# A change to a kernel

A Trainium2 kernel in Tile for eight cores. Each change is traced through the code before it is run; then its result is given, and at the end why.

## The inputs

From the reference program:

~~~python
kernel_name = 'mk_conv_seq_d2_conv_nchw128_84f03d'
~~~

The reference program's inputs, by name, type and shape, before any split over the cores:

~~~text
x: bfloat16 [4, 128, 64, 64]
L0_conv_norm_w: bfloat16 [128]
L0_conv_norm_b: bfloat16 [128]
L0_conv_qkv_w: bfloat16 [384, 128]
L0_conv_qkv_b: bfloat16 [384]
L0_conv_proj_w: bfloat16 [128, 128]
L0_conv_proj_b: bfloat16 [128]
L1_conv_w1: bfloat16 [128, 128, 3, 3]
L1_conv_alpha1: bfloat16 [1]
L1_conv_gamma1: bfloat16 [128]
L1_conv_beta1: bfloat16 [128]
L1_conv_w2: bfloat16 [128, 128, 3, 3]
L1_conv_alpha2: bfloat16 [1]
L1_conv_gamma2: bfloat16 [128]
L1_conv_beta2: bfloat16 [128]
~~~

## The kernel

This version passes the check below.

~~~python
import numpy as np
import concourse.bass as bass
from concourse import mybir
from concourse.kernels.custom_comms.operand import get_peer_info
from concourse.libnrt import PhysicalAddress, logical_to_physical_core_id
F32 = mybir.dt.float32
BF16 = mybir.dt.bfloat16
ACTF = mybir.ActivationFunctionType
ALU = mybir.AluOpType
NCHUNK = 4
CH = 512
NKB = 32
DV = 3072
EPS = 1e-5
GROUPS8 = [list(range(8))]
def input_shard_spec():
    return {"x": (("core_a", "core_b"), None, None, None)}
def _consts(nc):
    p = np.arange(128)
    ident = np.eye(128, dtype=np.float32)
    grp = (p[:, None] // 16 == p[None, :] // 16).astype(np.float32) / 16.0
    sel = np.zeros((128, 3), np.float32)
    for r in range(8):
        sel[2 * r, 0] = -0.125
        sel[2 * r + 1, 1] = 0.125
        sel[2 * r, 2] = 0.125
    allc = np.concatenate([ident, grp, sel], axis=1)
    return nc.inline_tensor(allc, name="const_pack")
def kernel(tc, ins, outs):
    nc = tc.nc
    x = ins["x"]
    out = outs[0]
    V, S, T, G = nc.vector, nc.scalar, nc.tensor, nc.gpsimd
    const_d = _consts(nc)
    mk_d = nc.inline_tensor(np.tile(np.array([[0.0, 1.0], [1.0, 0.0]], np.float32)[:, None, :], (1, 128, 1)), name="mk_tab")
    pid = nc.sync.partition_id()
    half_sp = pid % 2
    with (
        tc.sbuf_pool(name="persist", bufs=1) as pp,
        tc.sbuf_pool(name="work", bufs=2) as wp,
        tc.sbuf_pool(name="pexp", bufs=5) as ep,
        tc.psum_pool(name="ps", bufs=1) as ps,
    ):
        PE, POOL = mybir.EngineType.PE, mybir.EngineType.Pool
        xt = pp.tile([128, 4096], BF16, name="xt")
        xo = pp.tile([128, 2048], BF16, name="xo")
        xf = x[0].rearrange("c h w -> c (h w)")
        cpk = pp.tile([128, 259], F32, name="cpk")
        wqkv = pp.tile([128, 3, 128], BF16, name="wqkv")
        wproj = pp.tile([128, 128], BF16, name="wproj")
        vr = pp.tile([16, 128], BF16, name="vr")
        alr = pp.tile([1, 2], BF16, name="alr")
        mk = pp.tile([128, 2], F32, name="mk")
        w1r = pp.tile([128, 1152], BF16, name="w1r")
        w2r = pp.tile([128, 1152], BF16, name="w2r")
        def row(r, ap, eng=nc.gpsimd):
            eng.dma_start(out=vr[r : r + 1, :], in_=ap.rearrange("(o c) -> o c", o=1))
        for i in range(4):
            nc.sync.dma_start(out=xt[:, i * 1024 : (i + 1) * 1024], in_=xf[:, i * 1024 : (i + 1) * 1024])
        nc.sync.dma_start(out=cpk[:], in_=const_d[:, :])
        nc.sync.dma_start(out=wqkv[:], in_=ins["L0_conv_qkv_w"].rearrange("(t o) c -> o t c", t=3))
        row(0, ins["L0_conv_norm_w"])
        row(1, ins["L0_conv_norm_b"])
        nc.gpsimd.dma_start(out=vr[2:5, :], in_=ins["L0_conv_qkv_b"].rearrange("(t c) -> t c", t=3))
        xs = x[0, :, bass.ds(half_sp * 32, 32), :].rearrange("c h w -> c (h w)")
        nc.sync.dma_start(out=xo[:], in_=xs)
        row(5, ins["L0_conv_proj_b"])
        row(6, ins["L1_conv_gamma1"])
        row(7, ins["L1_conv_beta1"])
        row(8, ins["L1_conv_gamma2"])
        row(9, ins["L1_conv_beta2"])
        nc.gpsimd.dma_start(out=alr[:, 0:1], in_=ins["L1_conv_alpha1"].rearrange("(a o) -> a o", o=1))
        nc.gpsimd.dma_start(out=alr[:, 1:2], in_=ins["L1_conv_alpha2"].rearrange("(a o) -> a o", o=1))
        nc.sync.dma_start(out=wproj[:], in_=ins["L0_conv_proj_w"][:, :])
        nc.sync.dma_start(out=w1r[:], in_=ins["L1_conv_w1"].rearrange("o i a b -> o (i a b)"))
        nc.sync.dma_start(out=w2r[:], in_=ins["L1_conv_w2"].rearrange("o i a b -> o (i a b)"))
        nc.sync.dma_start(out=mk[:], in_=mk_d[bass.ds(half_sp, 1), :, :].rearrange("a p f -> (a p) f"))
        pidv = nc.vector.partition_id()
        partner = (pidv // 2) * 2 + (1 - pidv % 2)
        identf = cpk[:, 0:128]
        grpf = cpk[:, 128:256]
        sel = cpk[0:16, 256:259]
        warm = pp.tile([1, 2], F32, name="warm")
        V.memset(warm[:], 0.0)
        S.preload_act_table_set("natural_log_exp_and_others")
        S.activation(out=warm[:, 1:2], in_=warm[:, 0:1], func=ACTF.Exp)
        ones = pp.tile([128, 32], BF16, name="ones")
        V.memset(ones[:], 1.0)
        onesr = pp.tile([1, 128], BF16, name="onesr")
        V.memset(onesr[:], 1.0)
        wdat = pp.tile([128, 512], BF16, name="wdat")
        V.memset(wdat[:], 0.0)
        mhalf = pp.tile([128, 1], F32, name="mhalf")
        V.memset(mhalf[:], -0.5)
        ident = pp.tile([128, 128], BF16, name="ident")
        S.copy(out=ident[:], in_=identf)
        def psa(nm="sa"):
            return ps.tile([128, 2048], F32, name=nm, tag="sa")
        def psb(nm="sb"):
            return ps.tile([128, 1024], F32, name=nm, tag="sb")
        def misc(nm="misc"):
            return ps.tile([128, 512], F32, name=nm, tag="misc")
        st = pp.tile([128, 6, 6], F32, name="st")
        mea = pp.tile([128, 2], F32, name="mea")
        meb = pp.tile([128, 2], F32, name="meb")
        junk = pp.tile([128, 1024], BF16, name="junk")
        for i, s0 in enumerate((0, 512, 1024, 2560, 3072, 3584)):
            V.bn_stats(out=st[:, i, :], in_=xt[:, s0 : s0 + 512])
        S.activation(out=junk[:], in_=xt[:, 1536:2560], func=ACTF.Copy, scale=1.0 / 4096.0, accum_out=meb[:, 0:1])
        S.activation(out=junk[:], in_=xt[:, 1536:2560], func=ACTF.Square, scale=1.0 / 64.0, accum_out=meb[:, 1:2])
        V.bn_aggr(out=mea[:], in_=st[:].rearrange("p a b -> p (a b)"))
        V.scalar_tensor_tensor(out=mea[:, 1:2], in0=mea[:, 0:1], scalar=mea[:, 0:1], in1=mea[:, 1:2], op0=ALU.mult, op1=ALU.add)
        me = pp.tile([128, 2], F32, name="me")
        V.scalar_tensor_tensor(out=me[:], in0=mea[:], scalar=DV / 4096.0, in1=meb[:], op0=ALU.mult, op1=ALU.add)
        wU = pp.tile([128, 384], BF16, name="wU")
        wS = pp.tile([128, 384], BF16, name="wS")
        wpT = pp.tile([128, 128], BF16, name="wpT")
        vf = pp.tile([128, 10], F32, name="vf")
        alf = pp.tile([128, 2], F32, name="alf")
        kT = [pp.tile([128, 4096], BF16, name=f"kT{p}") for p in range(2)]
        qT = [pp.tile([128, 2048], BF16, name=f"qT{p}") for p in range(2)]
        va = pp.tile([128, NKB, 128], BF16, name="va")
        qbias = pp.tile([128, 1], F32, name="qbias")
        gs = pp.tile([128, 2], F32, name="gs")
        gBb = pp.tile([128, 1], BF16, name="gBb")
        xpad = pp.tile([128, 68, 66], BF16, name="xpad")
        h1 = pp.tile([128, 34, 66], BF16, name="h1")
        cw = [pp.tile([128, 9, 128], BF16, name=f"cw{j}") for j in range(2)]
        qbs = [pp.tile([128, 1152], BF16, name=f"wqb{j}") for j in range(2)]
        qfs = [pp.tile([128, 1152], F32, name=f"wq{j}") for j in range(2)]
        pb = pp.tile([128, 1], F32, name="pb")
        bnp = pp.tile([128, 2, 4], F32, name="bnp")
        bst = [pp.tile([128, 5, 6], F32, name=f"bst{j}") for j in range(2)]
        y1 = [pp.tile([128, 512], F32, name=f"y1_{j}") for j in range(3)]
        gat = [pp.tile([128, 8, 512], BF16, name=f"gat{k}") for k in range(4)]
        def affine_tail(nv, negmean, rs, gamma, beta):
            V.tensor_scalar_mul(out=nv[:, 4:5], in0=rs, scalar1=gamma)
            V.scalar_tensor_tensor(out=nv[:, 5:6], in0=negmean, scalar=nv[:, 4:5], in1=beta, op0=ALU.mult, op1=ALU.add)
        with tc.manual_schedule(engines={PE, POOL}):
            def keep_warm(bank, n, w=512):
                for _ in range(n):
                    T.matmul(bank[:, 0:w], lhsT=wdat[:, 0:128], rhs=wdat[:, 0:w], start=True, stop=True)
            wb = psa("warmup")
            keep_warm(wb, 20)
            mt = ps.tile([128, 1024], BF16, name="mt", tag="misc")
            for t in range(3):
                T.transpose(mt[:, t * 128 : (t + 1) * 128], wqkv[:, t, :], ident[:])
            S.copy(out=wU[:], in_=mt[:, 0:384])
            mv5 = ps.tile([128, 1024], BF16, name="mv5", tag="sb")
            T.transpose(mv5[:, 0:5], vr[0:5, :], ident[0:5, 0:5])
            V.tensor_copy(out=vf[:, 0:5], in_=mv5[:, 0:5])
            gst = ps.tile([128, 512], F32, name="gst", tag="acc")
            T.matmul(gst[:, 0:2], lhsT=grpf, rhs=me[:], start=True, stop=True)
            keep_warm(wb, 9)
            V.tensor_copy(out=gs[:], in_=gst[:, 0:2])
            nvg = pp.tile([128, 6], F32, name="nvg")
            V.scalar_tensor_tensor(out=nvg[:, 0:1], in0=gs[:, 0:1], scalar=gs[:, 0:1], in1=gs[:, 1:2], op0=ALU.mult, op1=ALU.subtract)
            V.tensor_scalar(out=nvg[:, 1:2], in0=nvg[:, 0:1], scalar1=-1.0, scalar2=0.0, op0=ALU.mult, op1=ALU.max)
            V.tensor_scalar_add(out=nvg[:, 2:3], in0=nvg[:, 1:2], scalar1=EPS)
            G.tensor_tensor(out=nvg[:, 3:4], in0=nvg[:, 2:3], in1=mhalf[:], op=ALU.pow)
            V.tensor_scalar_mul(out=nvg[:, 4:5], in0=nvg[:, 3:4], scalar1=vf[:, 0:1])
            V.tensor_scalar_mul(out=wS[:, 128:256], in0=wU[:, 128:256], scalar1=nvg[:, 4:5])
            V.tensor_scalar_mul(out=wS[:, 0:128], in0=wU[:, 0:128], scalar1=nvg[:, 4:5])
            V.scalar_tensor_tensor(out=nvg[:, 0:1], in0=gs[:, 0:1], scalar=nvg[:, 4:5], in1=vf[:, 1:2], op0=ALU.mult, op1=ALU.subtract)
            V.tensor_scalar_mul(out=gBb[:], in0=nvg[:, 0:1], scalar1=-1.0)
            V.tensor_scalar_mul(out=wS[:, 256:384], in0=wU[:, 256:384], scalar1=nvg[:, 4:5])
            for t_ in gat:
                G.memset(t_[:], 0.0)
            G.memset(xpad[:, 0:36, :], 0.0)
            G.memset(h1[:], 0.0)
            def even_odd(t_, i, o, n=2):
                return t_[:, i * 512 : (i + 1) * 512].rearrange("p (a o k) -> p a o k", a=2, o=2)[:, :, o, :]
            def make_k(i):
                m = misc()
                T.matmul(m[:], lhsT=wS[:, 128:256], rhs=xt[:, i * 512 : (i + 1) * 512], start=True, stop=True)
                V.tensor_copy(out=kT[0][:, i * 512 : (i + 1) * 512], in_=m[:])
                V.tensor_copy(out=even_odd(kT[1][64:128], i, 1), in_=even_odd(kT[0][0:64], i, 1))
                V.tensor_copy(out=even_odd(kT[1][0:64], i, 0), in_=even_odd(kT[0][64:128], i, 0))
                yield
            def make_q(i, tile=None):
                m = misc() if tile is None else tile
                cols = slice(i * 512, (i + 1) * 512)
                T.matmul(m[:, 0:512], lhsT=wS[:, 0:128], rhs=xo[:, cols], start=True, stop=True)
                V.tensor_scalar_add(out=qT[0][:, cols], in0=m[:, 0:512], scalar1=qbias[:])
                V.tensor_copy(out=qT[1][64:128, cols], in_=qT[0][0:64, cols])
                V.tensor_copy(out=qT[1][0:64, cols], in_=qT[0][64:128, cols])
                yield
            def make_v(i):
                m = misc()
                for j in range(4):
                    kb = 4 * i + j
                    T.matmul(m[:, j * 128 : (j + 1) * 128], lhsT=xt[:, kb * 128 : (kb + 1) * 128], rhs=wS[:, 256:384], start=True, stop=True)
                V.tensor_copy(out=va[:, 4 * i : 4 * i + 4, :], in_=m[:].rearrange("p (a b) -> p a b", a=4))
                yield
            def params():
                m = ps.tile([128, 1024], BF16, name="mt", tag="misc")
                T.transpose(m[:, 0:128], wproj[:], ident[:])
                T.transpose(m[:, 128:138], vr[0:10, :], ident[0:10, 0:10])
                V.tensor_copy(out=wpT[:], in_=m[:, 0:128])
                V.tensor_copy(out=vf[:, 5:10], in_=m[:, 133:138])
                yield "evac"
                m = misc()
                T.matmul(m[:, 0:1], lhsT=wU[:, 256:384], rhs=gBb[:], start=True, stop=True)
                T.matmul(m[:, 1:3], lhsT=onesr[:], rhs=alr[:], start=True, stop=True)
                vb = pp.tile([128, 1], BF16, name="vb")
                V.tensor_add(out=vb[:], in0=m[:, 0:1], in1=vf[:, 4:5])
                V.tensor_copy(out=alf[:], in_=m[:, 1:3])
                yield "evac"
                m = misc()
                T.matmul(m[:, 0:1], lhsT=wpT[:], rhs=vb[:], start=True, stop=True)
                V.tensor_add(out=pb[:], in0=m[:, 0:1], in1=vf[:, 5:6])
                V.reciprocal(out=bnp[:, :, 0], in_=alf[:])
                neg = pp.tile([128, 2], F32, name="neg")
                V.tensor_scalar_mul(out=neg[:], in0=bnp[:, :, 0], scalar1=-1.0)
                V.tensor_max(out=neg[:], in0=neg[:], in1=bnp[:, :, 0])
                V.tensor_mul(out=bnp[:, :, 1], in0=neg[:], in1=alf[:])
                V.tensor_mul(out=neg[:], in0=neg[:], in1=neg[:])
                V.tensor_scalar_mul(out=bnp[:, :, 2], in0=neg[:], scalar1=EPS)
                for j in range(2):
                    V.tensor_mul(out=bnp[:, j, 3:4], in0=bnp[:, j, 1:2], in1=vf[:, 6 + 2 * j : 7 + 2 * j])
                for j in range(2):
                    wr = (w1r, w2r)[j]
                    q = qfs[j]
                    E = G
                    E.tensor_scalar(out=q[:], in0=wr[:], scalar1=bnp[:, j, 0:1], scalar2=3.0, op0=ALU.mult, op1=ALU.min)
                    E.tensor_scalar(out=q[:], in0=q[:], scalar1=-4.0, scalar2=3072.0, op0=ALU.max, op1=ALU.add)
                    E.tensor_scalar(out=q[:], in0=q[:], scalar1=-3072.0, scalar2=12582912.0, op0=ALU.add, op1=ALU.add)
                    E.tensor_scalar(out=qbs[j][:], in0=q[:], scalar1=-12582912.0, scalar2=0.0, op0=ALU.add, op1=ALU.add)
                yield
            def conv_tr(j, taps):
                m = ps.tile([128, 1024], BF16, name="mt", tag="misc")
                for n, t in enumerate(taps):
                    T.transpose(m[:, n * 128 : (n + 1) * 128], qbs[j][:].rearrange("p (i t) -> p i t", t=9)[:, :, t], ident[:])
                V.tensor_copy(out=cw[j][:, taps[0] : taps[-1] + 1, :], in_=m[:, 0 : len(taps) * 128].rearrange("p (a b) -> p a b", b=128))
                yield
            def conv_taps(dst, j, src, r0, nr):
                for t in range(9):
                    kh, kw = t // 3, t % 3
                    T.matmul(dst, lhsT=cw[j][:, t, :], rhs=src[:, r0 + kh : r0 + kh + nr, kw : kw + 64], start=(t == 0), stop=(t == 8))
                    yield
            def conv1_piece(k):
                r0, nr = ((1, 6), (7, 8), (15, 8))[k]
                m = misc()
                yield from conv_taps(m[:, 0 : nr * 64], 0, xpad, r0 + 1, nr)
                V.bn_stats(out=bst[0][:, k, :], in_=m[:, 0 : nr * 64])
                V.tensor_copy(out=y1[k][:, 0 : nr * 64], in_=m[:, 0 : nr * 64])
            def proj(c):
                m = misc()
                T.matmul(m[:], lhsT=wpT[:], rhs=atc[c][:], start=True, stop=True)
                resid(c, m, 0, 512)
                yield
            def resid(c, m, lo, n):
                r0 = 2 + 8 * c + lo // 64
                V.scalar_tensor_tensor(
                    out=xpad[:, r0 : r0 + n // 64, 1:65],
                    in0=m[:, lo : lo + n].rearrange("p (a b) -> p a b", b=64),
                    scalar=pb[:],
                    in1=xo[:, c * 512 + lo : c * 512 + lo + n].rearrange("p (a b) -> p a b", b=64),
                    op0=ALU.add,
                    op1=ALU.add,
                )
            SC = 32.0 ** -0.5
            sweeps = [(c, p) for c in range(NCHUNK) for p in range(2)]
            units = [(s, kb) for s in range(8) for kb in range(NKB)]
            groups = []
            i = 0
            while i < len(units):
                n = 2 if len(groups) % 2 == 0 else 1
                groups.append(units[i : i + n])
                i += n
            NG = len(groups)
            s_t, p_t, acc, atc = {}, {}, {}, {}
            def emit_scores(g):
                t = psa() if g % 2 == 0 else psb()
                s_t[g] = t
                for n, (s, kb) in enumerate(groups[g]):
                    c, p = sweeps[s]
                    for h in range(2):
                        r = 64 * (kb % 2) + 32 * h
                        T.matmul(
                            t[:, (2 * n + h) * CH : (2 * n + h + 1) * CH],
                            lhsT=kT[p ^ (kb % 2)][r : r + 32, kb * 128 : (kb + 1) * 128],
                            rhs=qT[p ^ (kb % 2)][r : r + 32, c * CH : (c + 1) * CH],
                            start=True,
                            stop=True,
                        )
            def emit_exp(g):
                n = len(groups[g])
                w = 2048 if g % 2 == 0 else 1024
                nm = "pa" if g % 2 == 0 else "pb"
                pt = ep.tile([128, w], BF16, name=nm, tag=nm)
                p_t[g] = pt
                S.activation(out=pt[:, 0 : n * 1024], in_=s_t.pop(g)[:, 0 : n * 1024], func=ACTF.Exp, scale=SC)
            def emit_pv(g, n):
                pt = p_t[g]
                s, kb = groups[g][n]
                c, p = sweeps[s]
                if s not in acc:
                    acc[s] = ps.tile([128, 512], F32, name="acc", tag="acc")
                a = acc[s]
                for h in range(2):
                    hh = 2 * p + h
                    rv = 64 * p + 32 * h
                    ro = 64 * (1 - p) + 32 * h
                    rhs = pt[:, (2 * n + h) * CH : (2 * n + h + 1) * CH]
                    T.matmul(a[rv : rv + 32, :], lhsT=va[:, kb, 32 * hh : 32 * hh + 32], rhs=rhs, start=(kb == 0), stop=(kb == NKB - 1), tile_position=(0, rv))
                    T.matmul(a[ro : ro + 32, :], lhsT=ones[:], rhs=rhs, start=(kb == 0), stop=(kb == NKB - 1), tile_position=(0, ro))
                if kb == NKB - 1 and s < 7:
                    finish_sweep(s)
            def finish_sweep(s):
                c, p = sweeps[s]
                a = acc.pop(s)
                cp = wp.tile([128, 512], F32, name="cp", tag="cp")
                V.tensor_copy(out=cp[:], in_=a[:])
                rec = wp.tile([128, 512], F32, name="rec", tag="rec")
                lo, hi = 64 * p, 64 * (1 - p)
                if p == 0:
                    atc[c] = wp.tile([128, 512], BF16, name="at", tag="at")
                V.reciprocal(out=rec[lo : lo + 64, :], in_=cp[hi : hi + 64, :])
                V.tensor_mul(out=atc[c][lo : lo + 64, :], in0=cp[lo : lo + 64, :], in1=rec[lo : lo + 64, :])
                if p == 1:
                    add_bg(now[0] + 3, proj(c))
                    add_bg(now[0] + 4, conv1_piece(c))
            later = []
            def add_bg(period, gen):
                later.append((period, gen))
                later.sort(key=lambda e: e[0])
            now = [0]
            m0, b0 = misc(), psb()
            qbt = ps.tile([128, 512], F32, name="qbt", tag="acc")
            T.matmul(m0[:], lhsT=wS[:, 128:256], rhs=xt[:, 0:512], start=True, stop=True)
            T.matmul(b0[:, 0:512], lhsT=wS[:, 0:128], rhs=xo[:, 0:512], start=True, stop=True)
            T.matmul(qbt[:, 0:1], lhsT=wU[:, 0:128], rhs=gBb[:], start=True, stop=True)
            V.tensor_add(out=qbias[:], in0=qbt[:, 0:1], in1=vf[:, 2:3])
            S.copy(out=kT[0][:, 0:512], in_=m0[:])
            S.copy(out=even_odd(kT[1][64:128], 0, 1), in_=even_odd(m0[0:64], 0, 1))
            V.tensor_scalar_add(out=qT[0][:, 0:512], in0=b0[:, 0:512], scalar1=qbias[:])
            V.tensor_copy(out=qT[1][64:128, 0:512], in_=qT[0][0:64, 0:512])
            V.tensor_copy(out=qT[1][0:64, 0:512], in_=qT[0][64:128, 0:512])
            V.tensor_copy(out=even_odd(kT[1][0:64], 0, 0), in_=even_odd(kT[0][64:128], 0, 0))
            head_bg = []
            for i in range(1, 8):
                head_bg += [make_k(i), make_v(i - 1)]
            head_bg.append(make_v(7))
            add_bg(8, make_q(1))
            add_bg(9, params())
            for k, taps in enumerate(([0, 1, 2, 3], [4, 5, 6, 7], [8])):
                add_bg(16 + k, conv_tr(0, taps))
            add_bg(19, make_q(2))
            add_bg(20, make_q(3))
            for k, taps in enumerate(([0, 1, 2, 3], [4, 5, 6, 7], [8])):
                add_bg(45 + k, conv_tr(1, taps))
            cur = [None]
            def bg_step(fill):
                if head_bg:
                    for _ in head_bg.pop(0):
                        pass
                    return
                if cur[0] is None and later and later[0][0] <= now[0]:
                    cur[0] = later.pop(0)[1]
                while cur[0] is not None:
                    if next(cur[0], "end") != "end":
                        return
                    cur[0] = later.pop(0)[1] if later and later[0][0] <= now[0] else None
                if fill:
                    keep_warm(misc("fill"), 1)
            pvq = []
            LAG = 2
            for k in range((NG + 1) // 2):
                now[0] = k
                emit_scores(2 * k)
                emit_exp(2 * k)
                if head_bg:
                    bg_step(False)
                n_pv = min(4, len(pvq) - LAG)
                filled = False
                for j in range(n_pv):
                    if j and groups[pvq[0][0]][pvq[0][1]][1] == 0:
                        break
                    emit_pv(*pvq.pop(0))
                    if j == 1:
                        bg_step(True)
                        filled = True
                if not filled:
                    bg_step(True)
                pvq += [(2 * k, n) for n in range(len(groups[2 * k]))]
                if 2 * k + 1 < NG:
                    emit_scores(2 * k + 1)
                    emit_exp(2 * k + 1)
                    pvq += [(2 * k + 1, n) for n in range(len(groups[2 * k + 1]))]
            for e in pvq:
                emit_pv(*e)
            for gen in [cur[0]] + [e[1] for e in later]:
                for _ in gen or ():
                    pass
            c, p = sweeps[7]
            a = acc.pop(7)
            rec = wp.tile([128, 512], F32, name="rec", tag="rec")
            lo, hi = 64 * p, 64 * (1 - p)
            m = psb("plast")
            halo_s = pp.tile([128, 256], BF16, name="halo_s")
            halo_r = pp.tile([128, 8, 256], BF16, name="halo_r")
            G.tensor_copy(out=halo_s[:, 0:128].rearrange("p (a b) -> p a b", a=2), in_=xpad[:, 2:4, 1:65])
            dmy = psa("dmy")
            keep_warm(dmy, 4)
            for n, q0 in enumerate((256, 0)):
                r_ = rec[lo : lo + 64, q0 : q0 + 256]
                S.activation(out=r_, in_=a[hi : hi + 64, q0 : q0 + 256], func=ACTF.Ln)
                S.activation(out=r_, in_=r_, func=ACTF.Exp, scale=-1.0)
                V.tensor_mul(out=atc[c][lo : lo + 64, q0 : q0 + 256], in0=a[lo : lo + 64, q0 : q0 + 256], in1=r_)
                T.matmul(m[:, q0 : q0 + 256], lhsT=wpT[:], rhs=atc[c][:, q0 : q0 + 256], start=True, stop=True)
                keep_warm(dmy, 1)
                if n == 0:
                    resid(c, m, 384, 128)
                    V.tensor_copy(out=halo_s[:, 128:256].rearrange("p (a b) -> p a b", a=2), in_=xpad[:, 32:34, 1:65])
                    resid(c, m, 256, 128)
                else:
                    resid(c, m, 0, 256)
            with tc.collective(replica_groups=GROUPS8, shared_outs=[halo_r[:]], sems=1) as cc:
                (recv,) = cc.sems
                inc = cc.remote_dma_broadcast_einops(halo_r[:], halo_s[:], remote_sem=recv, repeat="R p f -> S p R f")
                cc.wait_inc(recv, inc, acquire=[halo_r[:]])
            m3 = misc("m3")
            for _ in conv_taps(m3[:], 0, xpad, 24, 8):
                pass
            V.tensor_scalar_mul(
                out=xpad[:, 0:2, 1:65],
                in0=halo_r[:, bass.ds(partner, 1), 128:256].rearrange("p o (a b) -> p (o a) b", a=2),
                scalar1=mk[:, 0:1],
            )
            V.tensor_scalar_mul(
                out=xpad[:, 34:36, 1:65],
                in0=halo_r[:, bass.ds(partner, 1), 0:128].rearrange("p o (a b) -> p (o a) b", a=2),
                scalar1=mk[:, 1:2],
            )
            V.bn_stats(out=bst[0][:, 3, :], in_=m3[:])
            edge = ps.tile([128, 512], F32, name="edge", tag="acc")
            for t_ in range(9):
                kh, kw = t_ // 3, t_ % 3
                T.matmul(edge[:, 0:256], lhsT=cw[0][:, t_, :], rhs=xpad[:, kh : kh + 64, :].rearrange("p (e a) b -> p e a b", e=2)[:, :, 0:2, kw : kw + 64], start=(t_ == 0), stop=(t_ == 8))
            V.bn_stats(out=bst[0][:, 4, :], in_=edge[:, 64:192])
            def bn_exchange(j, npieces, bank):
                gamma, beta, eps = bnp[:, j, 3:4], vf[:, 7 + 2 * j : 8 + 2 * j], bnp[:, j, 2:3]
                bmv = pp.tile([128, 2], F32, name=f"bmv{j}")
                V.bn_aggr(out=bmv[:], in_=bst[j][:, 0:npieces, :].rearrange("p a b -> p (a b)"))
                V.scalar_tensor_tensor(out=bmv[:, 1:2], in0=bmv[:, 0:1], scalar=bmv[:, 0:1], in1=bmv[:, 1:2], op0=ALU.mult, op1=ALU.add)
                T.transpose(bank[0:2, 0:128], bmv[:], identf)
                ssend = pp.tile([2, 128], F32, name=f"ssend{j}")
                V.tensor_copy(out=ssend[:], in_=bank[0:2, 0:128])
                srecv = pp.tile([16, 128], F32, name=f"srecv{j}")
                with tc.collective(replica_groups=GROUPS8, shared_outs=[srecv[:]], sems=1) as cc:
                    (recv,) = cc.sems
                    inc = cc.remote_dma_broadcast_einops(srecv[:], ssend[:], remote_sem=recv, repeat="R p f -> S (R p) f")
                    cc.wait_inc(recv, inc, acquire=[srecv[:]])
                if j == 0:
                    keep_warm(dmy, 3)
                T.matmul(bank[:, 128:131], lhsT=srecv[:], rhs=sel, start=True, stop=True)
                if j == 0:
                    keep_warm(dmy, 6)
                g2 = pp.tile([128, 3], F32, name=f"g2_{j}")
                V.tensor_copy(out=g2[:], in_=bank[:, 128:131])
                nv = pp.tile([128, 6], F32, name=f"nv{j}")
                V.scalar_tensor_tensor(out=nv[:, 0:1], in0=g2[:, 0:1], scalar=g2[:, 2:3], in1=g2[:, 1:2], op0=ALU.mult, op1=ALU.add)
                V.tensor_scalar(out=nv[:, 1:2], in0=nv[:, 0:1], scalar1=0.0, scalar2=eps, op0=ALU.max, op1=ALU.add)
                G.tensor_tensor(out=nv[:, 3:4], in0=nv[:, 1:2], in1=mhalf[:], op=ALU.pow)
                affine_tail(nv, g2[:, 0:1], nv[:, 3:4], gamma, beta)
                return nv
            nv = bn_exchange(0, 5, psb("bnx0"))
            A1, B1 = nv[:, 4:5], nv[:, 5:6]
            abm = pp.tile([128, 4], F32, name="abm")
            def rows3(ap):
                return ap.rearrange("p (a b) -> p a b", b=64)
            hz = wp.tile([128, 512], BF16, name="hz", tag="hz")
            def h_act(r, src, k=None):
                sc, bi = (A1, B1) if k is None else (abm[:, 2 * k : 2 * k + 1], abm[:, 2 * k + 1 : 2 * k + 2])
                n = src.shape[-1] // 64
                S.activation(out=h1[:, r : r + n, 1:65], in_=rows3(src), func=ACTF.Relu, scale=sc, bias=bi)
            def h_dve(r, src):
                w = src.shape[-1]
                z = hz[:, (r % 8) * 64 : (r % 8) * 64 + w]
                V.tensor_scalar(out=z, in0=src, scalar1=A1, scalar2=B1, op0=ALU.mult, op1=ALU.add)
                V.tensor_scalar_max(out=h1[:, r : r + w // 64, 1:65], in0=rows3(z), scalar1=0.0)
            h_act(8, y1[1][:, 0:256])
            h_dve(16, y1[2][:, 0:128])
            h_act(12, y1[1][:, 256:512])
            h_dve(18, y1[2][:, 128:512])
            h_act(24, m3[:])
            h_dve(2, y1[0][:, 0:384])
            S.activation(out=h1[:, 1:33:31, 1:65], in_=rows3(edge[:, 64:192]), func=ACTF.Relu, scale=A1, bias=B1)
            V.tensor_scalar_mul(out=abm[:, 0:2], in0=nv[:, 4:6], scalar1=mk[:, 0:1])
            V.tensor_scalar_mul(out=abm[:, 2:4], in0=nv[:, 4:6], scalar1=mk[:, 1:2])
            h_act(0, edge[:, 0:64], 0)
            h_act(33, edge[:, 192:256], 1)
            c2s = psa("c2s")
            b2 = [psb("c2b")[:, 0:512], c2s[:, 0:512], ps.tile([128, 512], F32, name="c2c", tag="acc")[:], misc("c2d")[:]]
            n_st = 0
            for i in (1, 2, 0, 3):
                for r0, nr in ((0, 8),) if i < 3 else ((0, 4), (4, 4)):
                    dst = b2[i][:, r0 * 64 : (r0 + nr) * 64]
                    for _ in conv_taps(dst, 1, h1, 8 * i + r0, nr):
                        pass
                    V.bn_stats(out=bst[1][:, n_st, :], in_=dst)
                    n_st += 1
            nv = bn_exchange(1, 5, c2s[:, 512:1024])
            A2, B2 = nv[:, 4:5], nv[:, 5:6]
            fin = [pp.tile([128, 512], BF16, name=f"fin{k}") for k in range(4)]
            for i in range(4):
                tmp = wp.tile([128, 512], F32, name="ftmp", tag="ftmp")
                V.scalar_tensor_tensor(out=rows3(tmp[:]), in0=rows3(b2[i]), scalar=A2, in1=xpad[:, 2 + 8 * i : 10 + 8 * i, 1:65], op0=ALU.mult, op1=ALU.add)
                S.activation(out=fin[i][:], in_=tmp[:], func=ACTF.Relu, bias=B2)
            with tc.collective(replica_groups=GROUPS8, shared_outs=[g_[:] for g_ in gat], sems=4) as cc:
                sems = cc.sems
                for arm in tc.SwitchCoreId([POOL], n=128):
                    rank = arm.logical % 8
                    base = arm.logical - rank
                    def peer(r):
                        return PhysicalAddress.from_phys(logical_to_physical_core_id(base + r, arm.node_id_4), node_id=arm.node_id_4)
                    if rank == 0:
                        cc.wait_entry_barrier(synchronizes=[g_[:] for g_ in gat])
                        for k in range(4):
                            total = sum(bin(get_peer_info(peer(r), arm.pa).peer_dma_mask).count("1") for r in range(1, 8))
                            cc.wait_inc(sems[k], total, acquire=[gat[k][:]])
                    else:
                        info = get_peer_info(arm.pa, peer(0))
                        for k in range(4):
                            cc.remote_dma(gat[k][:, rank, :], fin[k][:], remote_sem=sems[k], pid=info.peer_pid, routing_id=info.peer_routing_id, dma_engine_mask=info.peer_dma_mask)
            of = out.rearrange("b c (g r) w -> c b g (r w)", g=8)
            for k in range(4):
                nc.sync.dma_start(out=of[:, 0, k, :], in_=fin[k][:])
            for k in range(4):
                for b in range(4):
                    eng = nc.sync if b % 2 == 0 else nc.scalar
                    lo_ = 1 if b == 0 else 0
                    eng.dma_start(
                        out=of[:, b, k + 4 * lo_ : 8 : 4, :],
                        in_=gat[k][:, 2 * b + lo_ : 2 * b + 2, :],
                    )
~~~

## The check

Each version is built for the chip and then run in the instruction-level simulator with its race detector on. The run must end, and the outputs must be finite and agree with the reference within bounds. A version can fail by a data race, a semaphore race, a deadlock, NaN or inf, wrong values, a read of memory that it has not written, or a refusal by the build. The simulator fills memory that was never written with NaN and refuses most reads of bytes that still belong to an earlier tile. Tile gives a tile its slot at its first write; tiles of one tag take their slots in the order in which the code first writes them, while other ready work may be reordered; a deadlock over slots is found when the kernel is built.

## Change 1, to the kernel above

~~~diff
--- before.py
+++ after.py
@@ -270,8 +270,9 @@
                 i += n
             NG = len(groups)
             s_t, p_t, acc, atc = {}, {}, {}, {}
-            def emit_scores(g):
+            def emit_scores(g, n_fill=0):
                 t = psa() if g % 2 == 0 else psb()
+                keep_warm(t, n_fill, 384)
                 s_t[g] = t
                 for n, (s, kb) in enumerate(groups[g]):
                     c, p = sweeps[s]
@@ -370,22 +371,25 @@
                 now[0] = k
                 emit_scores(2 * k)
                 emit_exp(2 * k)
-                if head_bg:
+                busy_pe = bool(head_bg)
+                if busy_pe:
                     bg_step(False)
                 n_pv = min(4, len(pvq) - LAG)
-                filled = False
+                filled, done_pv = False, 0
                 for j in range(n_pv):
                     if j and groups[pvq[0][0]][pvq[0][1]][1] == 0:
                         break
                     emit_pv(*pvq.pop(0))
+                    done_pv += 1
                     if j == 1:
                         bg_step(True)
                         filled = True
                 if not filled:
                     bg_step(True)
+                n_fill = 0 if busy_pe or done_pv > 3 else 4 - done_pv
                 pvq += [(2 * k, n) for n in range(len(groups[2 * k]))]
                 if 2 * k + 1 < NG:
-                    emit_scores(2 * k + 1)
+                    emit_scores(2 * k + 1, n_fill)
                     emit_exp(2 * k + 1)
                     pvq += [(2 * k + 1, n) for n in range(len(groups[2 * k + 1]))]
             for e in pvq:
~~~

### Trace

1. Hunks in order.
- `emit_scores(g, n_fill=0)` takes the score tile `t` (tag "sa" or "sb") and runs `keep_warm(t, n_fill, 384)` before the score matmuls. It touches columns 0:384 of the tile's first bank and reads `wdat`.
- The loop names `busy_pe`, taken before `bg_step(False)`, and adds the counter `done_pv`.
- `n_fill = 0 if busy_pe or done_pv > 3 else 4 - done_pv` goes only to the odd group's `emit_scores`, so only tag "sb" ever gets fills.

2. Operands of a fill: `T.matmul(bank[:, 0:w], lhsT=wdat[:, 0:128], rhs=wdat[:, 0:w], start=True, stop=True)` with w = 384. The output is 128 x 384 fp32, 1536 bytes of a 2048-byte bank. Both operands are bf16 in SBUF. `wdat` is 512 wide, and `V.memset(wdat[:], 0.0)` writes it before the first warmup. Legal and initialised.

3. Trip counts. There are 8*32 = 256 units, and groups alternate 2 and 1: 170 groups hold 255 units and group 170 holds one, so NG = 171 and k runs 0..85. `head_bg` has 15 entries and two go per period, so `busy_pe` is true for k = 0..7 and those periods add no fill.
- k=0: `n_pv` = min(4, -2), no PV, busy.
- k=1: queue 3, one PV, busy; the queue ends at 5.
- k=2: three PVs, queue back at 5, and so on.
- k=8: `busy_pe` is False, and a three-PV period gives `n_fill` = 1.

4. Sweep boundaries: the `break` fires for j > 0 at a unit with kb = 0, so `done_pv` may be 1, 2 or 3 there, giving 3, 2 or 1 fills. A later period with backlog can do four PVs and give 0. The count is never negative. At k=85, `2*k+1` = 171 is not below NG, so `n_fill` is computed but unused.

5. Can the zero products survive into the scores? Each odd group has one unit, so h = 0 writes `t[:, 0:512]` and h = 1 writes `t[:, 512:1024]`, both `start=True`. The PSUM page of the Trainium skill says such a matmul clears the written-bits of the bank over the quadrants written and overwrites. All 128 partitions and all 512 columns are rewritten. The exp reads `[:, 0:1024]`, made wholly of scores. The zeros vanish.

6. Does a fill hit another live group's bank? A "sb" tile is 1024 fp32, two whole banks. "sa" takes four, "misc" one and "acc" one, so all eight are used. The PV accumulation is open in "acc" with `start=(kb == 0)`, and a fill's clear is confined to its own bank. The partial sums are untouched.

7. Slot and deadlock: the tile's first write is now the fill instead of the first score. Both stand at the same point of the PE's fixed order, under `tc.manual_schedule(engines={PE, POOL})`. The previous "sb" tile is released by its exp, `s_t.pop(g)` in `emit_exp(2k-1)`, whose scores precede on PE. That exp depends on nothing after the fill. The order of first writes within "sb" is unchanged, so no new cycle forms.

8. Could ScalarE still be reading the bank when the fill writes? The fill goes through the tile `t`, so the slot wait on the previous reader attaches to it. The following exp waits for the scores, which end after the fills in PE order. No unordered reader is left.

9. Two TensorE writes from different row tiles of one tiling mode into one bank × quadrant are dangerous. The fill has K = 128 and covers all row groups; the h = 0 score has K = 32 at row 64*(kb%2), and both write the first bank. Can they overlap in the array? Small row tiles run together when they occupy distinct row groups. The fill occupies every row group, including the score's, so they are not the disjoint tiles the warning describes. The h = 1 score goes to the second bank, so the genuinely disjoint pair keeps separate banks. The kernel has the same shape in `params`: a K = 128 transpose into `m[:, 0:128]`, then a K = 10 one into the same bank.

10. Bookkeeping: the new counter does not alter `pvq`, the `bg_step` calls or `now[0]`. `keep_warm` is defined earlier in the same block. `filled, done_pv = False, 0` keeps the old meaning of `filled`. The even call `emit_scores(2 * k)` uses the default 0.

11. Weighing: the riskiest access is the full-array fill in the bank of the h = 0 score. It is closed by overlapping row groups and by that score's `start=True` over all 512 columns. The fills change only PE time, so the forecast is a pass, with a small remainder for a row-tile bank check.

Verdict before the run: it passes the check (chance of passing: 92 in 100).

### Result

The version passed the check.

## Why change 1 passed

A near version deadlocked:

~~~text
concourse.bass_interp.DeadlockException: Deadlock detected!
Tile mt_580 (needed by I-581, InstMatmult from kernel.py::197) is waiting for a slot of tag 'misc' of pool 'ps' (bufs=1); all of that tag's slots are held by filler_276.
If the tiles on a line above must be live at the same time, raise bufs= for their tag or give some of them another tag.
Core 0, ins I-582, InstMatmult from kernel.py::198 deadlocked waiting for instruction I-581, InstMatmult from kernel.py::197 to start in instruction I-582
Core 0, ins I-583, InstTensorCopy from kernel.py::199 deadlocked waiting for instruction I-582, InstMatmult from kernel.py::198 to complete in instruction I-583
[cut]
~~~

From that version to this one:

~~~diff
--- before.py
+++ after.py
@@ -271,6 +271,7 @@
             NG = len(groups)
             s_t, p_t, acc, atc = {}, {}, {}, {}
-            def emit_scores(g):
+            def emit_scores(g, n_fill=0):
                 t = psa() if g % 2 == 0 else psb()
+                keep_warm(t, n_fill, 384)
                 s_t[g] = t
                 for n, (s, kb) in enumerate(groups[g]):
@@ -367,5 +368,4 @@
             pvq = []
             LAG = 2
-            filler = misc("filler")
             for k in range((NG + 1) // 2):
                 now[0] = k
@@ -387,11 +387,8 @@
                 if not filled:
                     bg_step(True)
-                if not busy_pe and done_pv < 4:
-                    keep_warm(filler, 1, 256 if done_pv == 3 else 512)
-                    if done_pv < 2:
-                        keep_warm(filler, 1)
+                n_fill = 0 if busy_pe or done_pv > 3 else 4 - done_pv
                 pvq += [(2 * k, n) for n in range(len(groups[2 * k]))]
                 if 2 * k + 1 < NG:
-                    emit_scores(2 * k + 1)
+                    emit_scores(2 * k + 1, n_fill)
                     emit_exp(2 * k + 1)
                     pvq += [(2 * k + 1, n) for n in range(len(groups[2 * k + 1]))]
~~~

The fills are harmless because each one writes a score tile that its own group is about to overwrite. `keep_warm(t, n_fill, 384)` writes columns 0:384 of the fresh "sb" tile. The h = 0 score then writes `t[:, 0:512]` with `start=True`, so no zero product survives. The exp that reads the tile comes after the scores and releases the slot. No fill outlives its group.

The easiest place to break was slot lifetime. The near version took `filler = misc("filler")` once and wrote it from many trips. By the printed code, its first write falls at k=8, the first trip that is not `busy_pe`, after `make_q(1)` has used "misc". At k=9 `bg_step` starts `params()`, whose `mt` tile needs the only "misc" slot, while later trips still write `filler`. The message says exactly this: `mt_580` waits and the slot is "held by filler_276". The two transposes and the first `V.tensor_copy` in `params()` match the three instructions named.

The deciding rule comes from the message and the stated slot rule: with bufs=1, a tile still to be accessed keeps its slot, and a tile of that tag first written in between, in the PE's fixed order, cannot start. Here the fills reuse `t = psa() if g % 2 == 0 else psb()`, and `misc` is left to short-lived tiles.

The trace in hindsight. The forecast was right. Step 7 decided it: the fill takes the slot at the same point of the PE order as the first score did, and the previous "sb" tile is freed by an exp that needs nothing later. Step 5 closes the values. Recounting gives 15 `head_bg` entries, `busy_pe` true for k = 0..7, NG = 171, and one fill at k=8; at k=12 the break leaves `done_pv` 1 and three fills. Step 4 is loose in one case: it allows a `break` with `done_pv` 3, but in this loop the break leaves only 1 (k = 12, 44, 76) or 2 (k = 33, 65). A count of 3 is the ordinary period, and the verdict does not change. The pass settles slots when the kernel is built, and values in the simulator. Step 9's argument that a full-array matmul and a K = 32 one cannot overlap is an inference from the row-tile warning; that pair on a chip is not run.

To carry over. When filler matmuls are added to a loop, check which tile they write: a tile made before the loop and written on later trips holds its slot against every tile of that tag first written in between. A full-array fill (K = 128) into the group's own tile is safe where later `start=True` matmuls rewrite all of its partitions and columns before the read.
